# A change to a kernel

A Trainium2 kernel in raw Bass. Each change is traced through the code before it is run; then its result is given, and at the end why.

## The inputs

The reference program's inputs, by name, type and shape:

~~~text
x: float32 [2, 512, 512]
ctx_2048: float32 [2, 1024, 512]
mask_BxS2_bk0: bool [2, 1024]
mask_BxS2_ff1: float32 [2, 1024]
L0_attn_Wq: float32 [512, 512]
L0_attn_Wk: float32 [512, 512]
L0_attn_Wv: float32 [512, 512]
L0_attn_Wo: float32 [512, 512]
L0_ffn_gate_weight: float32 [16, 512]
L0_ffn_e_score_correction_bias: float32 [16]
L0_ffn_gate_proj: float32 [16, 352, 512]
L0_ffn_up_proj: float32 [16, 352, 512]
L0_ffn_down_proj: float32 [16, 512, 352]
L0_ffn_shared_gate_w: float32 [704, 512]
L0_ffn_shared_up_w: float32 [704, 512]
L0_ffn_shared_down_w: float32 [512, 704]
L1_attn_w_in: float32 [3072, 512]
L1_attn_w_out: float32 [512, 2048]
L1_attn_rms_w: float32 [512]
L1_xattn_Wq: float32 [512, 512]
L1_xattn_bq: float32 [512]
L1_xattn_Wk: float32 [512, 512]
L1_xattn_bk: float32 [512]
L1_xattn_Wv: float32 [512, 512]
L1_xattn_bv: float32 [512]
L1_xattn_Wqf: float32 [64, 32]
L1_xattn_Wkf: float32 [64, 32]
L1_xattn_Wo: float32 [512, 512]
L1_xattn_bo: float32 [512]
L1_ffn_w_shared1: float32 [512, 352]
L1_ffn_w_shared2: float32 [352, 512]
L1_ffn_w1: float32 [8, 512, 352]
L1_ffn_w2: float32 [8, 352, 512]
L1_ffn_w_router: float32 [512, 8]
~~~

## The kernel

This version passes the check below. Parts that the changes do not touch are left out, as marked.

~~~python
from contextlib import ExitStack
import concourse.bass as bass
from concourse import mybir
F32 = mybir.dt.float32
F32R = mybir.dt.float32r
BF16 = mybir.dt.bfloat16
I32 = mybir.dt.int32
U8 = mybir.dt.uint8
ALU = mybir.AluOpType
ACT = mybir.ActivationFunctionType
AX = mybir.AxisListType
P = 128
# ... lines 13 to 25 left out
class Signal:
    def __init__(self, sem):
        self.sem, self.value, self.by, self.planned, self.raised = sem, {}, {}, 0, {}
    def plan(self, key, by=1):
        assert key not in self.value, key
        self.planned += by
        self.value[key], self.by[key] = self.planned, by
    def after(self, *key):
        return self.sem, self.value[key]
    def up(self, *key):
        step = 16 if self.by[key] >= 16 else 1
        self.raised[key] = self.raised.get(key, 0) + step
        assert self.raised[key] <= self.by[key], key
        return self.sem, step
class Chain:
    def __init__(self, sem):
        self.sem, self.n = sem, 0
    def up(self):
        self.n += 1
        return self.sem, 1
    def now(self):
        return self.sem, self.n
class Kernel:
    def __init__(self, nc, t, ctx):
        self.nc, self.t, self.ctx = nc, t, ctx
        self.pe, self.act, self.dve, self.pool, self.sp = nc.tensor, nc.scalar, nc.vector, nc.gpsimd, nc.sync
        self.signals = {}
        self.d = Chain(ctx.enter_context(nc.semaphore("dve_chain")))
        self.g = Chain(ctx.enter_context(nc.semaphore("pool_chain")))
        self.bank = [ctx.enter_context(nc.psum_tensor(f"bank{i}", [P, 512], F32)) for i in range(8)]
    def event(self, name, stage=""):
        name = name if name in SHARED or not stage else f"{stage}_{name}"
        if name not in self.signals:
            self.signals[name] = Signal(self.ctx.enter_context(self.nc.semaphore(name)))
        return self.signals[name]
    def constants(self, t):
        e = self.pool
        self.ones, self.earlier = self.sb("ones", [P], BF16), self.sb("earlier", [P], BF16)
        self.upto, self.full, self.number = self.sb("upto", [16, 16]), self.sb("full", [7]), self.sb("number", [64])
        self.s_zeros, self.s_cleared, s_ones = self.event("zeros"), self.event("cleared"), self.event("ones")
        self.s_zeros.plan(())
        tiles = (6 * NTOK + 16 * (P - 1)) // P
        self.clearings = [(at, min(2, tiles - at)) for at in range(0, tiles, 2)]
        self.s_cleared.plan((), 16 * len(self.clearings))
        s_ones.plan(())
        e.memset(self.ones[:, :], 1.0)
        e.memset(self.earlier[:, :], 1.0)
        e.memset(self.upto[:, :, :], 1.0).then_inc(*s_ones.up())
        e.iota(self.full[:, :], pattern=[[P, 7]], base=P, channel_multiplier=0, allow_small_or_imprecise_dtypes=True)
        e.iota(self.number[:, :], pattern=[[1, 64]], base=0, channel_multiplier=0, allow_small_or_imprecise_dtypes=True)
        e.wait_ge(*s_ones.after())
        e.affine_select(out=self.earlier[:, :], in_=self.earlier[:, :], compare_op=ALU.is_ge, fill=0.0, base=-1,
                        pattern=[[1, P]], channel_multiplier=-1)
        e.affine_select(out=self.upto[:, :, :], in_=self.upto[:, :, :], compare_op=ALU.is_ge, fill=0.0, base=0,
                        pattern=[[1, 16], [-1, 16]], channel_multiplier=0).then_inc(*self.g.up())
        self.made = self.g.now()
        self.table = self.nc.dram_tensor("table", [tiles * P, D], F32).ap()
        self.pe_loaded = [self.pe.alloc_register(f"loaded{i}") for i in range(8)]
        self.pe_registers = [[self.pe.alloc_register(f"tile{g}_{i}") for i in range(8)] for g in range(2)]
        self.pool_loaded = [self.pool.alloc_register(f"expert_loaded{i}") for i in range(4)]
        self.sp_loaded = [self.sp.alloc_register(f"need_loaded{i}") for i in range(8)]
        self.sp_registers = [self.sp.alloc_register(f"need{i}") for i in range(8)]
        self.pool_registers = [self.pool.alloc_register(f"expert{i}") for i in range(5)]
    def context_ahead(self, ctxT):
        self.craw = self.sb("m_craw", [KD, SC], scope=self.ahead)
        self.s_context = [self.event(f"c{i}", "m") for i in range(2)]
        for s in self.s_context:
            s.plan((0,), 16)
        self.fetch_context = lambda: [self.sp.dma_start(self.craw[:, 2 * i:2 * i + 2, :], ctxT[0, :, 2 * i:2 * i + 2, :]).then_inc(
            *s.up(0)) for i, s in enumerate(self.s_context)]
    def clear_rows(self, zeros, at, n):
        self.sp.dma_start(self.table[at * P:(at + n) * P, :].rearrange("(n p) d -> p n d", p=P), zeros[:, :].rearrange(
# ... lines 98 to 106 stand in the diff
def product(pe, out, lhs, rhs, first=True, last=True, check=True):
    n = len(lhs)
    for i, ((lh, ll), (rh, rl)) in enumerate(zip(lhs, rhs)):
        for j, (a, b) in enumerate(((lh, rh), (lh, rl), (ll, rh))):
            m = pe.matmul(out, a, b, start=first and i == 0 and j == 0, stop=last and i == n - 1 and j == 2,
                          skip_group_check=not check)
    return m
def low_part(dve, lo, src, hi, scale=None, bias=None):
    hi = hi.bitcast(F32)
    if bias is not None:
        return dve.scalar_tensor_tensor(out=lo, in0=src, scalar=bias, in1=hi, op0=ALU.add, op1=ALU.subtract)
    if scale is not None:
        return dve.scalar_tensor_tensor(out=lo, in0=src, scalar=scale, in1=hi, op0=ALU.mult, op1=ALU.subtract)
    return dve.tensor_tensor(lo, src, hi, ALU.subtract)
class Norm:
    def __init__(self, k, name, sb, y=None, rms=None, banks=None):
        self.k, self.name, self.rms, self.banks = k, name, rms, banks or [i % 4 for i in range(NT)]
        n, self.roots = NT, 1 if rms is None else 2
        self.stats, self.moments, self.var = k.stats, sb("moments", [n]), sb("var", [self.roots * n])
        self.inverse, self.u = sb("inv", [self.roots * n]), sb("u", [self.roots * n])
        self.inv = self.inverse[:, (self.roots - 1) * n:]
        self.y = [sb(f"y{i}", [D])[:, :] for i in range(4)] if y is None else y
        self.slots, self.small_bank = min(n, len(self.y)), 6
        self.s_y, self.s_t, self.s_hi, self.s_lo = (k.event(f"n_{x}") for x in ("y", "t", "hi", "lo"))
        self.s_shift, self.s_x, self.s_w = k.event("shift", "n"), k.event("moved", "n"), k.event("rms", "n")
        for i in range(n):
            for s in (self.s_y, self.s_t, self.s_hi, self.s_lo):
                s.plan((name, i))
        if rms is not None:
            self.w, self.ln, self.shift = sb("w", [KD]), sb("ln", [n]), sb("shift", [n])
            self.s_shift.plan((name,))
            self.s_x.plan((name,))
            self.s_w.plan((name,), 16)
    def sp(self):
        if self.rms is not None:
            self.k.sp.dma_start(self.w[:, :], self.rms).then_inc(*self.s_w.up(self.name))
    def _inverse_root(self, ts):
        e, d = self.k.dve, self.k.d
        each = lambda a: a.rearrange("p (r t) -> p r t", r=self.roots)[:, :, ts]
        v, u, i, inverse = map(each, (self.var[:, :], self.u[:, :], self.small(0, self.roots), self.inverse[:, :]))
        e.tensor_scalar(i.bitcast(I32), v.bitcast(I32), 1, None, ALU.logical_shift_right).then_inc(*d.up())
        e.wait_ge(*d.now())
        e.tensor_scalar(i.bitcast(I32), i.bitcast(I32), -1.0, float(0x5F3759DF), ALU.mult, ALU.add).then_inc(*d.up())
        e.wait_ge(*d.now())
        for n in range(3):
            e.scalar_tensor_tensor(out=u, in0=i, scalar=-0.5, in1=v, op0=ALU.mult, op1=ALU.mult).then_inc(*d.up())
            e.wait_ge(*d.now())
            e.scalar_tensor_tensor(out=u, in0=u, scalar=1.0, in1=i, op0=ALU.mult, op1=ALU.mult).then_inc(*d.up())
            e.wait_ge(*d.now())
            e.scalar_tensor_tensor(out=i if n < 2 else inverse, in0=u, scalar=1.5, in1=i, op0=ALU.add,
                                   op1=ALU.mult).then_inc(*d.up())
            e.wait_ge(*d.now())
    def centre(self, i):
        e, X = self.k.dve, self.k.X
        if i >= self.slots:
            e.wait_ge(*self.s_t.after(self.name, i - self.slots))
        e.tensor_scalar(self.y[i % self.slots], X[:, i, :], self.moments[:, i:i + 1], self.inv[:, i:i + 1],
                        ALU.subtract, ALU.mult).then_inc(*self.s_y.up(self.name, i))
    def small(self, n, of=1):
        return self.k.bank[self.small_bank][:, n * NT:(n + of) * NT]
    def dve_head(self, ts=slice(0, NT)):
        e, d = self.k.dve, self.k.d
        even, odd = self.stats[:, ts, 1:3], self.stats[:, ts, 4:6]
        half, sums, twice, var, dif, mean = (x[:, ts] for x in (*(self.small(n) for n in (2, 3, 4, 5)), self.u[:, 0:NT],
                                                                self.moments[:, :]))
        e.wait_ge(*d.now())
        e.tensor_copy(half, even[:, :, 0]).then_inc(*d.up())
        e.tensor_copy(sums, even[:, :, 1]).then_inc(*d.up())
        e.wait_ge(*d.now())
# ... lines 176 to 211 left out
    def dve(self):
        self.dve_head()
        for i in range(self.slots):
            self.centre(i)
        for i in range(NT):
            self.dve_low(i)
            if i + self.slots < NT:
                self.centre(i + self.slots)
    def dve_half(self):
        self.dve_head()
        for i in range(TT):
            self.centre(i)
        if self.rms is not None:
            self.dve_shift()
            self.k.dve.wait_ge(*self.s_w.after(self.name))
        for i in range(TT):
            self.dve_low(i)
        for i in range(TT, self.slots):
            self.centre(i)
    def dve_parted(self, rest):
        self.dve_head(slice(0, TT))
        for i in range(TT):
            self.centre(i)
        for i in range(TT):
            self.dve_low(i)
        rest()
    def dve_second(self):
        self.small_bank = 7
        self.dve_head(slice(TT, NT))
        for i in range(TT, self.slots):
            self.centre(i)
    def dve_rest(self, i):
        self.dve_low(i)
        if i - TT + self.slots < NT:
            self.centre(i - TT + self.slots)
    def act_tile(self, i):
        e, ts, src = self.k.act, slice(i * P, i * P + P), self._turned(i)
        e.wait_ge(*self.s_t.after(self.name, i))
        if self.rms is None:
            m = e.activation(self.k.YH[:, :, ts], src, ACT.Copy)
        else:
            for c in range(KD):
                m = e.activation(self.k.YH[:, c, ts], src[:, c, :], ACT.Copy, scale=self.w[:, c:c + 1])
        m.then_inc(*self.s_hi.up(self.name, i))
    def act_half(self, meanwhile):
        meanwhile()
        if self.rms is not None:
            self.k.act.wait_ge(*self.s_w.after(self.name))
        for i in range(TT):
            self.act_tile(i)
    def act(self, meanwhile=lambda: None, then=lambda i: None):
        meanwhile()
        for i in range(NT):
            self.act_tile(i)
            then(i)
    def pe_tile(self, i):
        e = self.k.pe
        e.wait_ge(*self.s_y.after(self.name, i))
        if i >= 4:
            e.wait_ge(*self.s_lo.after(self.name, i - 4))
        for c in range(KD):
            m = e.transpose(self.k.bank[self.banks[i]][:, c * P:(c + 1) * P],
                            self.y[i % self.slots][:, c * P:(c + 1) * P], self.k.ident[:, :])
        m.then_inc(*self.s_t.up(self.name, i))
    def dve_mingled(self):
        self.dve_head()
        for i in range(TT):
            self.centre(i)
        for i in range(TT):
            self.dve_low(i)
# ... lines 282 to 288 stand in the diff
                self.k.warm(2)
    def pe_behind(self, i):
        before = [x for x in range(i) if self.banks[x] == self.banks[i]]
        if before:
            self.k.pe.wait_ge(*self.s_lo.after(self.name, before[-1]))
# ... lines 294 to 300 stand in the diff
                then(i - lag)
            self.pe_tile(i)
            self.k.warm(2)
        if then is not None:
            for i in range(NT - lag, NT):
# ... lines 306 to 312 stand in the diff
    def pool_tile(self, i):
        e, X = self.k.pool, self.k.X
        if i == 0:
            e.wait_ge(*self.s_shift.after(self.name))
        e.wait_ge(*self.s_y.after(self.name, i))
        m = e.tensor_scalar(X[:, i, :], X[:, i, :], self.ln[:, i:i + 1], self.shift[:, i:i + 1], ALU.mult, ALU.add)
        if i == NT - 1:
            m.then_inc(*self.s_x.up(self.name))
class Attention:
    SLOTS, SR, TR, OB = 3, 4, 3, 7
    E_AT = [0, 128, 384, 768]
    CHUNKS = [[(3, 0)], [(2, 0), (0, 384)], [(1, 0)]]
    P_AT = [0, 512, 1024, 896]
    TCHUNKS = [[(0, 0)], [(1, 0), (3, 384)], [(2, 0)]]
    P_CHUNK = [(0, 512), (512, 512), (1024, 256)]
    STEPS = 4
    def __init__(self, k, name, w_qkv, w_out, heads, qtiles, hd, rotary=None, rms=None):
        self.k, self.name, self.w_qkv, self.w_out = k, name, w_qkv, w_out
        self.heads, self.qtiles, self.hd, self.rotary = heads, qtiles, hd, rotary
        self.scale = float(hd) ** -0.5
        self.scope = s = ExitStack()
        sb = lambda nm, shape, dt=F32: k.sb(f"{name}_{nm}", shape, dt, s)
        self.kt, self.vt, self.wt = qtiles, qtiles + 1, qtiles + 2
        self.WH, self.WL = sb("WH", [2 * qtiles + 2, KD, P], F32R), sb("WL", [2 * qtiles + 2, KD, P], F32R)
        self.raw = sb("raw", [2, KD, P])
        self.QH, self.QL = sb("QH", [qtiles, NTOK], F32R), sb("QL", [qtiles, NTOK], F32R)
        if rotary is None:
            self.QS, self.KS = sb("QS", [heads, NTOK], F32R), sb("KS", [heads, NTOK], F32R)
        else:
            self.KH, self.KL = sb("KH", [heads, NTOK], F32R), sb("KL", [heads, NTOK], F32R)
            self.cos_sin = sb("cos_sin", [2, T])
        self.VH, self.VL = sb("VH", [heads, NT, P], F32R), sb("VL", [heads, NT, P], F32R)
        self.E = [sb(f"E{i}", [1280]) for i in range(self.SLOTS)]
        PHL = sb("PHL", [4, 1280], F32R)
        self.PH, self.PL = [PHL[:, i, :] for i in range(2)], [PHL[:, 2 + i, :] for i in range(2)]
        self.top, self.total, self.inv = (sb(x, [self.SLOTS, 4]) for x in ("top", "total", "inv"))
        self.f, self.g = ([sb(f"{x}{i}", [T], F32R)[:, :] for i in range(2)] for x in "fg")
        self.causal = sb("causal", [T], BF16)
        if rotary is None:
            self.zeros = sb("zeros", [D])
        self.norm = Norm(k, name, lambda nm, shape: sb(f"n_{nm}", shape),
                         [self.E[i][:, a * D:(a + 1) * D] for i in range(self.SLOTS) for a in range(2)], rms)
        self.head_rows = [(h, slice(h * hd, h * hd + hd)) for h in range(heads)]
        self.queries = [qtiles - 1] + list(range(qtiles - 1))
        self.per_step = [(b, r, h) for b in range(B) for r in self.queries for h in range(heads)]
        self.J = len(self.per_step)
        self.jobs = [(j,) + job for j in range(self.STEPS) for job in self.per_step]
        K, V = self.kt, self.vt
        if rotary is None:
            self.FIRST = [[("P", K, 0)], [("P", 0, 0)], [("P", V, 0)], [("T", 0)]]
            self.FILL = [[("P", K, 1), ("O", 2, -1), ("O", 3, -1)], [("P", 0, 1)], [("P", V, 1)],
                         [("O", 4, -1), ("O", 5, -1), ("T", 1)],
                         [("P", K, 0, 1), ("O", 6, -1), ("O", 7, -1)], [("P", 0, 0, 1)], [("P", V, 0, 1)],
                         [("O", 0), ("O", 1), ("T", 0, 1)]]
            self.SPLIT = {2: (K, 1), 3: (0, 1), 5: (V, 1), 6: (self.wt, 0)}
            self.LEAD = {K: 3, 0: 4, V: 2, self.wt: 2}
            self.NORM = {-2: [4, 5], -1: [6, 7]}
        else:
            self.FIRST = [[("P", K, 0)], [("P", 3, 0)], [("P", V, 0)], [("T", 0), ("P", 0, 0)]]
            self.FILL = [[("P", 1, 0)], [("P", 2, 0)], [("P", K, 1)], [("O", 4, -1), ("O", 5, -1)],
                         [("P", 3, 1)], [("O", 6, -1), ("O", 7, -1)], [("P", V, 1)], [("T", 1), ("P", 0, 1)],
                         [("P", 1, 1)], [("P", 2, 1)], [("P", K, 0, 1)], [("O", 0), ("O", 1)], [("P", 3, 0, 1)],
                         [("O", 2), ("O", 3)], [("P", V, 0, 1)], [("T", 0, 1), ("P", 0, 0, 1)]]
            self.SPLIT = {4: (K, 1), 5: (self.wt, 0), 6: (self.wt + 1, 0), 7: (self.wt + 2, 0), 8: (self.wt + 3, 0),
                          9: (3, 1), 10: (V, 1), 11: (0, 1), 12: (1, 1), 13: (2, 1)}
            self.LEAD = {}
            self.NORM = {m: [NT + m] for m in range(-TT, 0)}
        self.begin, self.M = -len(self.FIRST), len(self.jobs)
        self.VALUES = -2
        self.loops = range(self.begin, self.M + max(n for n, of in enumerate(self.FILL) for x in of if x[-1] == -1) + 1)
        self.plan()
    def fill(self, m):
        if m < 0:
            return [(x[0], 0) + x[1:] for x in self.FIRST[m - self.begin]] if m >= self.begin else []
# ... lines 387 to 395 left out
    def split(self, m):
        if m < self.begin:
            return [(0, self.kt), (0, self.queries[0])]
        if m < 0:
            rest = [self.vt] + list(range(self.qtiles - 1))
            return [(0, rest[m - self.begin])] if m - self.begin < len(rest) else []
# ... lines 402 to 407 left out
    def plan(self):
# ... lines 409 to 422 left out
        for m in [self.begin - 1] + list(self.loops):
            for x in self.split(m):
                self.loads.setdefault(m - (self.LEAD.get(x[1], 1) if m >= 0 else 1), []).append(x)
        self.s_zero.plan((N,))
        if self.rotary is not None:
            self.s_cs.plan((N,), 16)
        self.raw_slot, self.raw_free, split = {}, {}, []
        for m in [self.begin - 1] + list(self.loops):
# ... lines 431 to 436 left out
        self.shared_moves = [x for m in range(self.begin, 0) for x in self.projected(m)] if self.rotary is None else []
        self.slot, self.free, self.fill_bank, self.score_bank = {}, {}, {}, {}
        freed, ring, self.staged = [[], []], 0, {}
        for m in self.loops:
            for ci in range(3):
                if 0 <= m < self.M:
                    self.score_bank[m, ci], ring = ring % self.SR, ring + 1
            for x in self.fill(m):
                if m < 0 and len(self.fill_bank) < 4:
                    self.fill_bank[x] = 4 + len(self.fill_bank)
                else:
                    self.fill_bank[x], ring = ring % self.SR, ring + 1
                if x[0] == "P":
# ... lines 450 to 465 left out
                    if self.rotary is not None:
# ... lines 467 to 472 left out
                elif x[0] == "T":
# ... lines 474 to 492 left out
    def moves(self, j, c, b):
        s, hd, a = self.slot[j, c, b], self.hd, slice(b * T, b * T + T)
        f, g = self.f[s], self.g[s]
        if self.rotary is None:
# ... lines 497 to 507 left out
    def sp(self, entry):
# ... lines 509 to 511 left out
        for x in self.split(self.begin - 1):
            self._load(x)
        if self.rotary is not None:
            e.dma_start(self.cos_sin[:, :, :], self.rotary).then_inc(*self.s_cs.up(N))
        self.norm.sp()
        for x in self.split(self.begin):
            self._load(x)
        e.wait_ge(*self.s_zero.after(N))
        for m in self.loops:
            for x in self.loads.get(m, []):
                self._load(x)
            for x in self.projected(m - 2 if self.rotary is not None else m):
# ... lines 524 to 527 left out
            if self.rotary is not None:
                for x in self.projected(m):
                    self._turn(x)
            elif 2 <= m < 2 + len(self.k.clearings):
# ... lines 532 to 554 left out
    def pool(self, entry):
# ... lines 556 to 558 left out
        if self.rotary is None:
# ... lines 560 to 569 left out
        if self.rotary is not None:
            e.wait_ge(*self.norm.s_y.after(N, TT - 1))
        for x in self.split(self.begin - 1):
            self._pool_weights(*x)
        if self.rotary is not None:
            e.wait_ge(*self.s_cs.after(N))
        for m in self.loops:
            if self.rotary is not None:
# ... lines 578 to 598 left out
    def act(self, entry):
# ... lines 600 to 603 left out
        for m in self.loops:
            for x in self.split(m):
                self._act_weights(*x)
            if 2 <= m < self.M + 2:
                for ci, (at, size) in enumerate(self.P_CHUNK):
                    bank = self.k.bank[self.SR + (3 * (m - 2) + ci) % self.TR]
# ... lines 610 to 621 left out
            if self.rotary is not None and m >= 0:
                self._act_rotated(m - 1)
            self._act_fill(m)
            if self.rotary is not None and m == self.VALUES:
                self._act_rotated(m - 2)
            if m < 0:
# ... lines 628 to 631 left out
                for i in self.NORM.get(m, []):
                    self.norm.act_tile(i)
            if self.rotary is not None and m == self.VALUES:
# ... lines 635 to 647 left out
    def _act_first_weights(self):
        for x in self.split(self.begin - 1):
# ... lines 650 to 657 left out
    def _act_fill(self, m):
        e, N = self.k.act, self.name
        for x in self.fill(m):
# ... lines 661 to 681 left out
            if self.rotary is not None:
# ... lines 683 to 686 left out
    def dve(self, entry, loaded=None):
# ... lines 688 to 695 left out
        if self.rotary is not None:
            e.wait_ge(*self.s_cs.after(N))
        e.wait_ge(*self.s_zero.after(N))
        for m in self.loops:
            if m == self.M and self.rotary is None:
# ... lines 701 to 715 left out
            if self.rotary is not None:
                for x in self.projected(m - 2):
                    s = self.slot[x]
                    e.wait_ge(*self.s_rhi.after(N, *x))
                    low_part(e, self.f[s], self.f[s].bitcast(F32), self.g[s],
                             scale=self.scale if x[1] < self.qtiles else None).then_inc(*self.s_lo.up(N, *x))
                for x in self.projected(m - 1):
                    self._dve_rotate(x)
            if 2 <= m < self.M + 2:
                for ci, (at, size) in enumerate(self.P_CHUNK):
                    bank = self.k.bank[self.SR + (3 * (m - 2) + ci) % self.TR]
                    e.wait_ge(*self.s_phi.after(N, m - 2, ci))
                    low_part(e, self.PL[m % 2][:, at:at + size], bank[:, 0:size],
                             self.PH[m % 2][:, at:at + size]).then_inc(*self.s_plo.up(N, m - 2, ci))
            self._dve_fill(m)
            if m == self.begin + 1 and loaded is not None:
                self.norm.dve_second()
            for i in self.NORM.get(m, []):
                self.norm.dve_rest(i)
            if 3 <= m < self.M + 3 and self.jobs[m - 3][3] == self.heads - 1:
                j, b, r, h = self.jobs[m - 3]
                a = slice(b * T, b * T + T)
                e.wait_ge(*self.s_ohi.after(N, j, r, b))
                low_part(e, self.QL[:, r, a], self.k.bank[self.OB][:, :], self.QH[:, r, a]).then_inc(
                    *self.s_olo.up(N, j, r, b))
    def _stats(self, loaded, tiles):
        for i in tiles:
            if i % 2 == 0:
                self.k.dve.wait_ge(*loaded[i // 2])
            self.k.row_stats(i)
    def _dve_rotate(self, x):
        e, N, s = self.k.dve, self.name, self.slot[x]
        f, g = self.f[s].bitcast(F32), self.g[s].bitcast(F32)
        e.wait_ge(*self.s_turn[s].after(N, *x))
        e.tensor_tensor(f, f, self.cos_sin[:, 0, :], ALU.mult).then_inc(*self.s_p1.up(N, *x))
        e.wait_ge(*self.s_p1.after(N, *x))
        e.wait_ge(*self.s_p2.after(N, *x))
        e.tensor_tensor(f, f, g, ALU.add).then_inc(*self.s_p3.up(N, *x))
    def _dve_fill(self, m):
        e, N, X = self.k.dve, self.name, self.k.X
        for x in self.fill(m):
            bank = self.k.bank[self.fill_bank[x]]
            if x[0] == "P":
                _, j, c, b = x
                if c == self.vt or self.rotary is not None:
                    continue
                s = self.slot[x[1:]]
                e.wait_ge(*self.s_hi.after(N, j, c, b))
                low_part(e, self.f[s], bank[:, :], self.g[s], scale=self.scale if c < self.qtiles else None).then_inc(
                    *self.s_lo.up(N, j, c, b))
            elif x[0] == "T":
                _, j, b = x
                src, bs = bank[:, :].rearrange("p (i c) -> p i c", i=TT), slice(b * TT, b * TT + TT)
                e.wait_ge(*self.s_vhi.after(N, j, b))
                for h, cs in self.head_rows:
                    i = low_part(e, self.VL[:, h, bs, cs], src[:, :, cs], self.VH[:, h, bs, cs], scale=1.0)
                i.then_inc(*self.s_vlo.up(N, j, b))
            else:
                _, j, g = x
                e.wait_ge(*self.s_out.after(N, j, g))
                if j:
                    e.wait_ge(*self.s_x.after(N, j - 1, g))
                elif g == 0 and self.norm.rms is not None:
                    e.wait_ge(*self.norm.s_x.after(N))
                e.tensor_tensor(X[:, g, :], bank[:, :], X[:, g, :], ALU.add).then_inc(*self.s_x.up(N, j, g))
                if j == self.STEPS - 1:
                    e.wait_ge(*self.s_x.after(N, j, g))
                    self.k.row_stats(g)
    def pe(self, entry):
        e, N = self.k.pe, self.name
        if entry is not None:
# ... lines 787 to 797 stand in the diff
                self._pe_fill(m, emptied)
            for i in self.NORM.get(m, []):
                self.norm.pe_tile(i)
                emptied[i % 4] = self.norm.s_lo.after(N, i)
            if 3 <= m < self.M + 3:
                self._pe_values(m - 3, emptied)
    def _pe_fill(self, m, emptied):
        e, N, Q = self.k.pe, self.name, self.qtiles
        y = lambda kk, a: (self.k.YH[:, kk, a], self.k.YL[:, kk, a])
        for x in self.fill(m):
            bk = self.fill_bank[x]
            bank = self.k.bank[bk]
            if x[0] == "P":
                _, j, c, b = x
                e.wait_ge(*self.s_wlo.after(N, j, c))
                if j == 0:
                    e.wait_ge(*self.norm.s_lo.after(N, b * TT + TT - 1))
                if bk in emptied:
                    e.wait_ge(*emptied[bk])
                product(e, bank[:, :], [(self.WH[:, c, kk, :], self.WL[:, c, kk, :]) for kk in range(KD)],
                        [y(kk, slice(b * T, b * T + T)) for kk in range(KD)]).then_inc(*self.s_proj.up(N, j, c, b))
                emptied[bk] = (self.s_vev.after(N, j, b) if c == self.vt else
                               self.s_hi.after(N, j, c, b) if self.rotary is not None else self.s_lo.after(N, j, c, b))
            elif x[0] == "T":
                _, j, b = x
                staged = self.staged[j, b]
                e.wait_ge(*self.s_vev.after(N, j, b))
                if bk in emptied:
                    e.wait_ge(*emptied[bk])
                for i in range(TT):
                    t = e.transpose(bank[:, i * P:(i + 1) * P], staged[:, i * P:(i + 1) * P], self.k.ident[:, :])
                t.then_inc(*self.s_vt.up(N, j, b))
                emptied[bk] = self.s_vlo.after(N, j, b)
            else:
                _, j, g = x
                if bk in emptied:
                    e.wait_ge(*emptied[bk])
                if g == 0:
                    e.wait_ge(*self.s_wlo.after(N, j, self.wt + Q - 1))
                if g % TT == 0:
                    e.wait_ge(*self.s_olo.after(N, j, self.queries[-1], g // TT))
                a = slice(g * P, g * P + P)
                product(e, bank[:, :], [(self.QH[:, r, a], self.QL[:, r, a]) for r in range(Q)],
                        [(self.out_weights(self.WH, r), self.out_weights(self.WL, r)) for r in range(Q)]).then_inc(
                    *self.s_out.up(N, j, g))
                emptied[bk] = self.s_x.after(N, j, g)
    def _pe_scores(self, m, emptied):
        e, N = self.k.pe, self.name
        j, b, r, h = self.jobs[m]
        if h % (self.heads // 2) == 0:
            part = h // (self.heads // 2)
            e.wait_ge(*self.s_stack[self.slot[j, r, b]][part].after(N, j, r, b))
            if r == self.queries[0]:
                e.wait_ge(*self.s_stack[self.slot[j, self.kt, b]][part].after(N, j, self.kt, b))
        for ci, chunk in enumerate(self.CHUNKS):
            bk = self.score_bank[m, ci]
            bank = self.k.bank[bk]
            if bk in emptied:
                e.wait_ge(*emptied[bk])
            for i, off in chunk:
                w = P * (i + 1)
                qs, ks = slice(b * T + i * P, b * T + i * P + P), slice(b * T, b * T + w)
                if self.rotary is None:
                    t = e.matmul(bank[:, off:off + w], self.QS[0:96, h, qs], self.KS[0:96, h, ks], start=True, stop=True)
                else:
                    for x, keys in enumerate((self.KH, self.KL)):
                        t = e.matmul(bank[:, off:off + w], (self.QH, self.QL)[h][:, r, qs], keys[:, h, ks],
                                     start=x == 0, stop=x == 1)
            t.then_inc(*self.s_s.up(N, m, ci))
            emptied[bk] = self.s_mx.after(N, m, chunk[-1][0])
    def _pe_transposes(self, m, emptied):
        e, N, sl = self.k.pe, self.name, m % self.SLOTS
        for ci, chunk in enumerate(self.TCHUNKS):
            bk = self.SR + (3 * m + ci) % self.TR
# ... lines 872 to 906 left out
class Memory:
# ... lines 908 to 955 left out
    def sp(self, entry):
        e = self.k.sp
        e.wait_ge(*entry)
        for b in range(B):
            e.dma_start(self.ma[:, b, :], self.mask[b].rearrange("(a n) -> a n", a=1).broadcast_to([P, SC])).then_inc(
# ... lines 961 to 1047 left out
    def dve(self, entry):
# ... lines 1049 to 1059 left out
        for n in range(NT + 2):
# ... lines 1061 to 1064 left out
            elif n < NT:
# ... lines 1066 to 1118 left out
        emptied = {}
# ... lines 1120 to 1144 left out
        emptied[bk] = self.s_x.after(i)
# ... lines 1146 to 1180 left out
class Mixture:
    XB, OB, UB, DB = 3, 2, 3, 3
    READ = 16
# ... lines 1184 to 1324 left out
    def sp(self, entry):
# ... lines 1326 to 1328 left out
        if self.bias is not None:
            e.dma_start(self.bs[:, :], self.bias.rearrange("(a n) -> a n", a=1).broadcast_to([P, self.R])).then_inc(
# ... lines 1331 to 1347 left out
    def _landed(self, i):
# ... lines 1349 to 1351 left out
        elif i < self.READ:
# ... lines 1353 to 1359 left out
        elif i == self.READ:
# ... lines 1361 to 1510 left out
        e, N, bank = self.k.act, self.name, self.k.bank
# ... lines 1512 to 1568 left out
        e, N, X, bank = self.k.dve, self.name, self.k.X, self.k.bank
# ... lines 1570 to 1667 left out
    def _largest(self, v, above):
        e, d, R, top = self.k.dve, self.k.d, self.R, self.top
        best, nth, both = self.banked(0, 384, [NT, 8]), self.banked(7, 256, [NT, R]), self.banked(7, 384, [NT, R])
        of, equal = self.scratched("of", "early", [NT]), self.scratched("equal", "early", [NT, R])
        each = lambda a: a.rearrange("p (t a) -> p t a", a=1).broadcast_to([P, NT, R])
# ... lines 1673 to 1676 left out
        least = best[:, :, top - 1:top].broadcast_to([P, NT, R])
# ... lines 1678 to 1695 left out
    def _route(self):
# ... lines 1697 to 1700 left out
        each = lambda a: a.rearrange("p (t a) -> p t a", a=1).broadcast_to([P, NT, R])
# ... lines 1702 to 1709 left out
        if self.bias is not None:
# ... lines 1711 to 1720 left out
            for to in (cb, ch):
                e.tensor_tensor(to, sc, bs.rearrange("p (a r) -> p a r", a=1).broadcast_to([P, NT, R]),
# ... lines 1723 to 1738 left out
            e.tensor_tensor(gt, c4, gf.rearrange("p (n a) -> p n a", a=1).broadcast_to([P, NT * G, S_]),
# ... lines 1740 to 1779 left out
        end, before, place = late("end", [R]), early("before", [R]), late("place", [NT, R])
# ... lines 1781 to 1783 left out
        e.tensor_tensor(more, count.rearrange("p (r a) -> p r a", a=1).broadcast_to([P, R, 7]),
                        self.k.full[:, :].rearrange("p (a x) -> p a x", a=1).broadcast_to([P, R, 7]),
# ... lines 1786 to 1791 left out
        e.scalar_tensor_tensor(out=below, in0=tiles.rearrange("p (a r) -> p a r", a=1).broadcast_to([P, R, R]),
# ... lines 1793 to 1802 left out
        e.scalar_tensor_tensor(out=place, in0=before.rearrange("p (a r) -> p a r", a=1).broadcast_to([P, NT, R]),
# ... lines 1804 to 1851 left out
    def _tables(self, end, ones, count):
# ... lines 1853 to 1861 left out
        for a in range(0, NR, 4 * NT):
# ... lines 1863 to 1865 left out
            e.tensor_tensor(past[0:1, 0:n, :], self.k.number[0:1, a:a + n].rearrange("p (s a) -> p s a", a=1).broadcast_to([1, n, R]),
                            end[0:1, :].rearrange("p (a r) -> p a r", a=1).broadcast_to([1, n, R]), ALU.is_ge).then_inc(*d.up())
# ... lines 1868 to 1879 left out
        e, N, bank = self.k.pe, self.name, self.k.bank
        e.wait_ge(*entry)
        self.norm.pe_mingled()
        emptied = {r: self.norm.s_lo.after(N, i) for i, r in enumerate(self.norm.banks)}
# ... lines 1884 to 1920 left out
        emptied[0] = self.s_xlo.after(N, i)
# ... lines 1922 to 1928 left out
        emptied[bk] = self.s_turned.after(N, b)
# ... lines 1930 to 1940 left out
    def _pe_places(self, emptied):
# ... lines 1942 to 1947 left out
        for i in range(NT):
            e.matmul(out[:, (i + 1) * R:], self.k.ones[:, :], self.chosen[:, i:i + 1, :].broadcast_to([P, NT - i, R]),
                     start=False, stop=False, skip_group_check=True)
        e.matmul(out, self.k.ones[:, :], self.chosen[:, NT:, :].broadcast_to([P, NT + 1, R]), start=False, stop=True).then_inc(*self.s_pos.up(N))
        emptied[0] = self.s_place.after(N)
# ... lines 1953 to 1972 left out
        e, N, bank = self.k.pe, self.name, self.k.bank
# ... lines 1974 to 2007 left out
        emptied[bk] = self.s_ev.after(N, n)
# ... lines 2009 to 2013 left out
class Linear:
# ... lines 2015 to 2118 left out
    def _everywhere(self, to, of):
        return self.k.sp.dma_start(to[:, :], self.t[of].rearrange("(a n) -> a n", a=1).broadcast_to([P, D]))
# ... lines 2121 to 2202 left out
    def act(self, entry):
        e, bank = self.k.act, self.k.bank
# ... lines 2205 to 2236 left out
        for b in range(B):
            for c in range(KD + 1):
# ... lines 2239 to 2252 left out
                elif b == 0 and c == 3:
# ... lines 2254 to 2284 left out
    def dve(self, entry):
        e, d, bank, X = self.k.dve, self.k.d, self.k.bank, self.k.X
# ... lines 2287 to 2323 left out
        for b in range(B):
            for c in range(KD + 1):
# ... lines 2326 to 2337 left out
                elif b == 0 and c == KD:
# ... lines 2339 to 2359 left out
        e, bank = self.k.dve, self.k.bank
        before = (b, i - 1) if i else (b - 1, CT - 1)
        e.wait_ge(*self.s_vp.after(b, i))
        if b or i:
            e.wait_ge(*self.s_vlo.after(*before))
        e.tensor_tensor(self.v[:, :, 0:self.HD], bank[4][:, :].rearrange("p (h e) -> p h e", e=self.HD),
                        self.bv[:, :].rearrange("p (h e) -> p h e", e=self.HD), ALU.add).then_inc(*self.s_v.up(b, i))
        for c in range(2):
            e.wait_ge(*self.s_f.after(b, i, c))
            if b or i:
                e.wait_ge(*self.s_kflo.after(*before, c))
            e.tensor_scalar(self.kf[:, c * 512:c * 512 + 512], bank[(2 * i + c) % 4][:, :], 0.0, self.am[:, i:i + 1],
                            ALU.max, ALU.mult).then_inc(*self.s_kf.up(b, i, c))
        e.wait_ge(*self.s_vhi.after(b, i))
        low_part(e, self.vHL[i % 2][:, 1, :, :], self.v[:, :, :], self.vHL[i % 2][:, 0, :, :]).then_inc(
            *self.s_vlo.up(b, i))
        for c in range(2):
            fs = slice(c * 512, c * 512 + 512)
            e.wait_ge(*self.s_kfhi.after(b, i, c))
            low_part(e, self.kfL[i % 2][:, fs], self.kf[:, fs], self.kfH[i % 2][:, fs]).then_inc(
                *self.s_kflo.up(b, i, c))
    def _divide(self, b, i):
        e, d, HD, VA = self.k.dve, self.k.d, self.HD, self.VA
        for c in range(2):
            nu = self.k.bank[4 + (2 * i + c) % 4][:, 0:8 * VA].rearrange("p (h e) -> p h e", e=VA)
            dh = self.den[:, i % 2, 8 * c:8 * c + 8]
            e.wait_ge(*self.s_read.after(b, i, c))
            e.tensor_scalar(dh, nu[:, :, HD], 1e-8, None, ALU.add).then_inc(*d.up())
            e.wait_ge(*d.now())
            e.reciprocal(dh, dh).then_inc(*d.up())
            e.wait_ge(*d.now())
            if c == 0 and (b or i >= 2):
                e.wait_ge(*(self.s_ot.after(b, i - 2) if i >= 2 else self.s_ot.after(b - 1, TT - 2 + i)))
            e.tensor_tensor(self.o[i % 2][:, 8 * c * HD:8 * (c + 1) * HD].rearrange("p (h e) -> p h e", e=HD),
                            nu[:, :, 0:HD], dh.rearrange("p (h a) -> p h a", a=1).broadcast_to([P, 8, HD]),
                            ALU.mult).then_inc(*self.s_o.up(b, i, c))
    def pe(self, entry):
        e, bank = self.k.pe, self.k.bank
        e.wait_ge(*entry)
        emptied = {}
        for b in range(B):
            for i in range(CT):
                if i % 4 == 0:
                    self._pe_keys(b, i // 4, emptied)
                self._pe_values_and_features(b, i, emptied)
                if i >= 1:
                    self._pe_contract(b, i - 1, emptied)
                if b == 0:
                    r = self.norm.banks[i]
                    e.wait_ge(*emptied[r])
                    self.norm.pe_tile(i)
                    emptied[r] = self.norm.s_lo.after("lin", i)
            self._pe_contract(b, CT - 1, emptied)
        e.wait_ge(*self.s_wlo_dve.after("q", KD - 2))
        e.wait_ge(*self.s_wlo_pool.after("q", KD - 1))
        e.wait_ge(*self.norm.s_lo.after("lin", NT - 1))
        for b in range(B):
            for c in range(KD + 1):
                if c < KD:
                    self._pe_query(b, c, emptied)
                if c >= 1:
                    self._pe_features(b, c - 1, emptied)
            for i in range(TT + 2):
                if i < TT:
                    self._pe_readout(b, i, emptied)
                if 1 <= i <= TT:
                    self._pe_transposes(b, i - 1, emptied)
                if i >= 2:
                    self._pe_project(b, i - 2, emptied)
    def _pe_keys(self, b, h, emptied):
        e, hs = self.k.pe, slice(h * 512, h * 512 + 512)
# ... lines 2431 to 2436 stand in the diff
                e.wait_ge(*emptied[c])
            for kk in range(KD):
                if b == 0 and h == 0 and c == 0:
                    e.wait_ge(*self.s_clo_dve.after(0, 0, kk))
                m = product(e, self.k.bank[c][:, :], [self.weights("k", kk, slice(c * P, c * P + P))],
                            [(self.CH[:, kk, hs], self.CL[:, kk, hs])], first=kk == 0, last=kk == KD - 1)
            m.then_inc(*self.s_k.up(b, h, c))
            emptied[c] = self.s_klo.after(b, h, c)
    def _pe_values_and_features(self, b, i, emptied):
        e, bank = self.k.pe, self.k.bank
        a, ka = slice(i * P, i * P + P), slice(i % 4 * P, i % 4 * P + P)
        if b == 0 and i == 0:
            e.wait_ge(*self.s_wlo_dve.after("v", KD - 1))
        if 4 in emptied:
            e.wait_ge(*emptied[4])
        product(e, bank[4][:, :], [(self.CH[:, kk, a], self.CL[:, kk, a]) for kk in range(KD)],
                [self.weights("v", kk, slice(0, D)) for kk in range(KD)]).then_inc(*self.s_vp.up(b, i))
        emptied[4] = self.s_v.after(b, i)
        for c in range(2):
            r = (2 * i + c) % 4
            e.wait_ge(*emptied[r])
            for d in range(2):
                if b == 0 and i == 0 and c == 0 and d == 0:
                    e.wait_ge(*self.s_flo.after("q"))
                if i % 4 == 0:
                    e.wait_ge(*self.s_klo.after(b, i // 4, 2 * c + d))
                m = product(e, bank[r][:, d * 256:(d + 1) * 256],
                            [(self.KH[:, 2 * c + d, ka], self.KL[:, 2 * c + d, ka])],
                            [(self.F["k"][0][:, :], self.F["k"][1][:, :])])
            m.then_inc(*self.s_f.up(b, i, c))
            emptied[r] = self.s_kf.after(b, i, c)
    def _pe_contract(self, b, i, emptied):
        e, bank, VA = self.k.pe, self.k.bank, self.VA
        e.wait_ge(*self.s_vlo.after(b, i))
        e.wait_ge(*self.s_kflo.after(b, i, 1))
        for r, ps in self.PAIRS.items():
            n = len(ps) * 4 * VA
            if i == 0:
                if r in emptied:
                    e.wait_ge(*emptied[r])
                e.matmul(bank[r][:, 0:n], self.k.identb[:, :], self.zerob[:, 0:n], start=True, stop=False)
            for d, p in enumerate(ps):
                fs, at = slice(p * P, p * P + P), d * 4 * VA
                both = self.vHL[i % 2][:, :, 2 * p:2 * p + 2, :].rearrange("p x h e -> p x (h e)")
                e.matmul(bank[r][:, at:at + 4 * VA], self.kfH[i % 2][:, fs], both, start=False, stop=False,
                         skip_group_check=True)
                m = e.matmul(bank[r][:, at:at + 2 * VA], self.kfL[i % 2][:, fs], both[:, 0, :], start=False, stop=False,
                             skip_group_check=True)
            if i == CT - 1:
                e.matmul(bank[r][:, 0:n], self.k.identb[:, :], self.zerob[:, 0:n], start=False, stop=True).then_inc(
                    *self.s_sum.up(b, r))
                emptied[r] = self.s_acc.after(b, r)
        m.then_inc(*self.s_c.up(b, i))
    def _pe_query(self, b, c, emptied):
        e, r = self.k.pe, c % 2
        e.wait_ge(*emptied[r])
        product(e, self.k.bank[r][:, :], [self.weights("q", kk, slice(c * P, c * P + P)) for kk in range(KD)],
                [(self.k.YH[:, kk, b * T:b * T + T], self.k.YL[:, kk, b * T:b * T + T])
                 for kk in range(KD)]).then_inc(*self.s_q.up(b, c))
        emptied[r] = self.s_qlo.after(b, c)
    def _pe_features(self, b, c, emptied):
        e = self.k.pe
        e.wait_ge(*self.s_qlo.after(b, c))
        for d in range(2):
            p = 2 * c + d
            r, fs = 2 + p % 2, slice(d * P, (d + 1) * P)
            e.wait_ge(*emptied[r])
            product(e, self.k.bank[r][:, :], [(self.F["q"][0][:, fs], self.F["q"][1][:, fs])],
                    [(self.KH[:, c, :], self.KL[:, c, :])]).then_inc(*self.s_qf.up(b, p))
            emptied[r] = self.s_qflo.after(b, p)
# ... lines 2507 to 2528 left out
        emptied[r] = self.s_olo.after(b, i)
# ... lines 2530 to 2538 left out
        emptied[r] = self.s_x.after(b, i)
# ... lines 2540 to 2545 left out
def program(nc, t):
    with ExitStack() as ctx:
# ... lines 2548 to 2550 left out
        k.ident, k.identb = k.sb("ident", [P]), k.sb("identb", [P], BF16)
        s_in = [k.event(f"x_in{i}") for i in range(4)]
        s_zero, s_ident, s_identb, s_end = (k.event(x) for x in ("zeroed", "ident", "identb", "stored"))
# ... lines 2554 to 2568 left out
        k.dve.tensor_copy(k.identb[:, :], k.ident[:, :]).then_inc(*s_identb.up())
# ... lines 2570 to 2574 left out
        stages = (
# ... lines 2576 to 2579 left out
                lambda: Attention(k, "a1", t["a1_qkv"], t["a1_wo"], heads=2, qtiles=4, hd=64, rotary=t["rotary"],
# ... lines 2581 to 2602 left out
def _laid_out(i):
# ... lines 2604 to 2630 left out
    a["rotary"] = np.stack([np.tile(co, (4, 1)), np.concatenate([-si, si, -si, si])], axis=1)
# ... lines 2632 to 2665 left out
~~~

## The check

Each version is built for the chip and then run in the instruction-level simulator with its race detector on. The run must end, and the outputs must be finite and agree with the reference within bounds. A version can fail by a data race, a semaphore race, a deadlock, NaN or inf, wrong values, a read of memory that it has not written, or a refusal by the build. The simulator fills memory that was never written with NaN and refuses most reads of bytes that still belong to an earlier tile.

## Change 1, to the kernel above

~~~diff
--- before.py
+++ after.py
@@ -98,9 +98,9 @@
             "p (a d) -> p a d", a=1).broadcast_to([P, n, D])).then_inc(*self.s_cleared.up())
     def row_stats(self, i):
         self.dve.bn_stats(self.stats[:, i, :], self.X[:, i, :]).then_inc(*self.d.up())
-    def warm(self, n):
+    def warm(self, n, bank=7):
         for _ in range(n):
-            self.pe.matmul(self.bank[7][:, :], self.identb[:, :], self.identb[:, :].rearrange("p (a c) -> p a c", a=1).broadcast_to(
+            self.pe.matmul(self.bank[bank][:, :], self.identb[:, :], self.identb[:, :].rearrange("p (a c) -> p a c", a=1).broadcast_to(
                 [P, KD, P]), start=True, stop=True)
     def sb(self, name, shape, dt=F32, scope=None):
         return (scope or self.ctx).enter_context(self.nc.sbuf_tensor(name, [P] + list(shape), dt))
@@ -282,7 +282,7 @@
         for i in range(TT, NT):
             self.centre(i)
     def pe_mingled(self):
-        self.k.warm(9)
+        self.k.warm(19)
         for i in range(TT):
             self.pe_tile(i)
             if i < TT - 1:
@@ -294,7 +294,7 @@
         self.pe_tile(i)
     def pe(self, then=None):
         e, lag = self.k.pe, 2
-        self.k.warm(9)
+        self.k.warm(22)
         for i in range(NT):
             if then is not None and i >= lag:
                 e.wait_ge(*self.s_lo.after(self.name, i - lag))
@@ -306,7 +306,7 @@
                 e.wait_ge(*self.s_lo.after(self.name, i))
                 then(i)
     def pe_half(self):
-        self.k.warm(9)
+        self.k.warm(24)
         for i in range(TT):
             self.pe_tile(i)
             self.k.warm(2)
@@ -787,11 +787,20 @@
             e.wait_ge(*entry)
         emptied = {}
         self.norm.pe_half()
+        idle = {self.begin: 6, 0: 18, 1: 5, 2: 4, 3: 7} if self.rotary is not None else {}
         for m in self.loops:
+            if m < 0:
+                self.k.warm(idle.get(m, 0))
+            elif m == 0 and m in idle:
+                e.wait_ge(*emptied[self.SR])
+                self.k.warm(idle[m], self.SR)
             if m == 0 and self.rotary is not None:
                 self._pe_fill(m, emptied)
             if 0 <= m < self.M:
                 self._pe_scores(m, emptied)
+            if m > 0 and m in idle:
+                e.wait_ge(*emptied[self.SR])
+                self.k.warm(idle[m], self.SR)
             if 2 <= m < self.M + 2:
                 self._pe_transposes(m - 2, emptied)
             if m or self.rotary is None:
@@ -2431,6 +2440,9 @@
         if b == 0 and h == 0:
             e.wait_ge(*self.s_wlo_pool.after("k", KD - 1))
         else:
+            if b and h == 0:
+                e.wait_ge(*emptied[0])
+                self.k.warm(9, 0)
             self._context_split(e, b, h)
         for c in range(KD):
             if c in emptied:
~~~

### Trace

1. The hunks in order.
- `warm(self, n, bank=7)`: the filler matmul may target any bank; default 7 as before. Operand `identb`, 4 x 128 = 512 fp32 columns.
- `pe_mingled`: 9 to 19 fillers, bank 7.
- `Norm.pe`: 9 to 22 fillers, bank 7.
- `pe_half`: 9 to 24 fillers, bank 7.
- `Attention.pe`: table `idle`, filled only for rotary; 6 fillers into bank 7 at m = -4; at m = 0, 1, 2, 3 a wait on `emptied[self.SR]` (key 4) and 18, 5, 4, 7 fillers into bank 4.
- `Linear._pe_keys`: for b = 1, h = 0 a wait on `emptied[0]` and 9 fillers into bank 0.

2. Is the parameterised matmul legal? The output `self.bank[bank][:, :]` is [128, 512] fp32, 2048 bytes, exactly one bank. Both operands are bf16 in SBUF; the moving one is [128, 4, 128] with a zero step. `start=True, stop=True` makes each a closed group: it overwrites the bank and can spoil a partial sum only if some group is open in that same bank. So each new bank needs two checks: no open group, no other engine still using it.

3. The three larger counts. Each loop stands where 9 fillers stood, with no wait between the old and new ones, and TensorE matmuls start and complete in program order, as the Trainium skill's TensorE page states. Could a DVE user of bank 7 be ordered only against the first 9? `dve_second` sets `small_bank = 7`; DVE reaches it after `_dve_fill(begin)`, where the non-rotary form waits `s_hi.after(N, 0, K, 0)`. That value follows the product of m = -4, which follows all 24 fillers and the later `warm(2)` calls on PE. For the mixture, `banked(7, ...)` belongs to routing, after the norm's tiles, and the fillers precede `pe_tile(0)`. More fillers before a tile are covered by that tile's `s_t`.

4. `identb`: written once by `k.dve.tensor_copy(k.identb...)` with `s_identb`. The wait for it is in lines left out, but the new fillers in `pe_half` extend a run that begins at the same spot, so the bytes read and the moment of the first read are unchanged.

5. Non-rotary attention: `idle = {}`. For m < 0 `idle.get(m, 0)` is 0 and `range(0)` issues nothing; `m in idle` is false for the rest. No access is added.

6. Rotary, m = -4 (`FIRST` has four entries, so begin = -4). `warm(6)` goes to bank 7 straight after the last `warm(2)` of `pe_half`, with no instruction between. Who else holds bank 7? `plan` gives the first four fills banks 4, 5, 6, 7: K to 4, ("P",3,0) to 5, V to 6, ("T",0) to 7. T is issued at m = -1, later on the same PE. `dve_head` uses bank 6 unless `dve_second` runs. Does it run in a rotary stage? It needs `loaded`; the calling line is not printed. If it did run, DVE at begin+1 would not be held by the rotary branch of `_dve_fill`, which does `continue`. However `dve_parted` never calls `dve_shift`, while the rotary code expects `norm.s_x` from pool through `s_shift` where rms is present, so the `loaded` path appears to serve the stage without rms. The printed lines point to no clash: at m = -3, -2, -1 `idle` gives 0.

7. Rotary, m = 0: `e.wait_ge(*emptied[self.SR])`. Is key 4 present? `_pe_fill(-4)` set `emptied[4] = self.s_hi.after(N, 0, K, 0)`. Later negative fills use 5, 6, 7 and then `ring % SR`, which is 0 for ("P",0,0); the norm line sets `emptied[i % 4]`, only 0 to 3. So the key exists and holds that value.
Does `s_hi` cover every reader of bank 4? In the rotary branch the low part reads `self.f[s]`, not the bank: `low_part(e, self.f[s], self.f[s].bitcast(F32), self.g[s], ...)`, and `_dve_fill` skips P. The ACT reading lines are left out, but `emptied` is the release that the kernel itself gives this bank. Can the wait hang? Its product was issued four trips before, so nothing that PE has yet to issue is needed by ACT's fill of m = -4. Satisfied.

8. Middle trips. Score banks are `ring % 4`, so 0 to 3; later fills the same; values use OB = 7. Transposes of job n use 4 + (3n + ci) % 3, so chunk 0 always sits in bank 4. At m = 1 no transposes have run, `emptied[4]` is still the old `s_hi`, and 5 fillers write a free bank. At m = 2 the 4 fillers precede `_pe_transposes(0)` on the same queue, so the transposes overwrite finished filler.

9. m = 3: bank 4 now holds job 0's chunk 0. Its readers are ACT (`s_phi`) and DVE, `low_part(e, self.PL[...], bank[:, 0:size], ...)` raising `s_plo(N, 0, 0)` after waiting `s_phi`. The assignment of `emptied` inside `_pe_transposes` is left out; DVE being the last reader, `s_plo` is the natural release, and transposes of job 1 need bank 4 free in the same way.
Deadlock? The new wait stands after `_pe_scores(3)`, directly before `_pe_transposes(1)`, whose first chunk reuses bank 4. Only fillers without increments come between, so PE must meet this release at that place anyway. DVE's trip 2 needs scores(2) and fills up to 1, all issued by then; the P chunks of job 0 were produced at m = 2. No cycle.

10. Stale filler: after m = 3 the transposes of job 1 write bank 4 before any reader, held by the transposes' own signal. Chunk 0 of `TCHUNKS` covers 512 columns of `P_CHUNK`, so no filler column is read.

11. Linear, b = 1, h = 0: key 0 exists, since `_pe_keys(0, ...)` and `_pe_query` (r = c % 2) both set it. Whatever the last b = 0 use of bank 0 was, the loop right below does `if c in emptied: e.wait_ge(*emptied[c])` with c = 0 on the same entry. Only `_context_split` lies between; its body is left out, but it receives no `emptied`, so it cannot change the entry. `_pe_contract` leaves a group open only while i runs from 0 to CT - 1, and b = 0's group closed with `stop=True`. Bank 0 therefore holds no open sum. The first key product starts with `first=kk == 0`, overwriting the filler.

12. Semaphores: the new waits reuse planned values and increments are not added, so `up` counts and `planned` stay equal. Waiting twice on one value with `wait_ge` is harmless.

13. Weighing: no new increment, no new buffer, and every new bank write follows the release that the next real write of that bank uses. The riskiest access is the filler into bank 4 at m = 3, closed by `e.wait_ge(*emptied[self.SR])` together with the `s_plo` increment of DVE; the residual doubt is the omitted body of `_pe_transposes` and bank 7 at m = -4. The forecast is a pass.

Verdict before the run: it passes the check (chance of passing: 88 in 100).

### Result

The version passed the check. It also gave the right result on a Trainium2 chip.

## Why change 1 passed

A near version failed with a data race:

~~~text
PsumBankConflict: PSUM bank conflict (core 0): Activation READ(bank7) and the earlier PE WRITE(bank7) both use PSUM bank 7, partitions 0-31, and nothing orders them: the earlier instruction is PE instruction #5175 and engine Activation is only synchronized with PE instructions through #5141.
Prior Instruction I-22088 :  PE Matmult out=[dt.float32@bank7_set:[[512, 128], [1, 512]]] in=[dt.bfloat16@identb_set:[[128, 128], [0, 4], [1, 128]], dt.bfloat16@identb_set:[[128, 128], [1, 128]]] start_tensor_calc=True stop_tensor_calc=True tile_size=(128, 128) tile_position=(0, 0) 
[cut]
~~~

From that version to this one:

~~~diff
--- before.py
+++ after.py
@@ -790,12 +790,16 @@
         idle = {self.begin: 6, 0: 18, 1: 5, 2: 4, 3: 7} if self.rotary is not None else {}
         for m in self.loops:
-            if m <= 0:
+            if m < 0:
                 self.k.warm(idle.get(m, 0))
+            elif m == 0 and m in idle:
+                e.wait_ge(*emptied[self.SR])
+                self.k.warm(idle[m], self.SR)
             if m == 0 and self.rotary is not None:
                 self._pe_fill(m, emptied)
             if 0 <= m < self.M:
                 self._pe_scores(m, emptied)
-            if m > 0:
-                self.k.warm(idle.get(m, 0))
+            if m > 0 and m in idle:
+                e.wait_ge(*emptied[self.SR])
+                self.k.warm(idle[m], self.SR)
             if 2 <= m < self.M + 2:
                 self._pe_transposes(m - 2, emptied)
~~~

The place most easily broken is the filler inside `Attention.pe`: its 512 fp32 columns, written with `start=True`, overwrite a whole PSUM bank, so any reader of that bank must have finished. From m = 0 on, the fillers use bank 4 (`self.SR`), each run behind `e.wait_ge(*emptied[self.SR])`, the release that the bank's next real writer needs anyway. At m = 0 that is `s_hi` of the product of m = -4.

The near version put these fillers into the default bank 7 with no wait. `plan` gives bank 7 to the fourth fill, ("T",0), which PE writes at m = -1 and ACT and DVE evacuate. Its `self.k.warm(idle.get(m, 0))` at m = 0 could overwrite it first. The message names an Activation read of bank 7 and an `identb` matmul as the unordered write. Likely that is this pair: after the last transpose of ("T",0) come 12 matmuls of ("P",0,0), 4 transposes of norm tile 7 and 18 fillers, 34 in all, and 5175 - 5141 = 34 if only these count.

The fillers at m < 0 stay in bank 7 safely: only m = -4 has any, before ("T",0) writes there.

The rule, in the message and the Trainium skill's PSUM page: two engines must not use one bank and quadrant unordered.

The trace in hindsight. Steps 7 to 9 decided it, tying each bank-4 filler to the bank's release. Step 11 is false in "`_pe_query` (r = c % 2) both set it": `_pe_query` runs only after both batches' context loops, so at b = 1, h = 0 the key comes from `_pe_keys` and from `_pe_values_and_features`, where (2 * i + c) % 4 gives 0. The key still exists. Step 11 also moved past the early wait without asking whether its release needs `_context_split`; the run shows no hang.

Step 13 is too wide in "every new bank write follows the release": that holds for the fillers in banks 4 and 0, while the added fillers in bank 7 have no wait of their own and are safe by their place in PE's order. Steps 6, 7, 9 and 13 rested on left-out lines or a guess: the `loaded` path, the body of `_pe_transposes`, ACT's readers. The result settles the doubts of step 13, bank 4 at m = 3 and bank 7 at m = -4, for this program.

To carry over. When filler matmuls are added between real work, list which engines may still be reading the bank they overwrite at each trip, and check that the fillers stand behind that bank's own release.
